# A change to a kernel

A Trainium2 kernel in raw Bass. Each change is traced through the code before it is run; then its result is given, and at the end why.

## The inputs

From the reference program:

~~~python
kernel_name = 'mk_gnn_preln_d2_gnn_r8_d529f2'
~~~

The reference program's inputs, by name, type and shape:

~~~text
x: float32 [6250, 512]
src: int32 [100000]
dst: int32 [100000]
L0_gnn_W: float32 [8, 512, 64]
L0_gnn_att_w: float32 [8, 128]
L1_gnn_norm1_g: float32 [512]
L1_gnn_norm1_b: float32 [512]
L1_gnn_norm2_g: float32 [512]
L1_gnn_norm2_b: float32 [512]
L1_gnn_W_conv: float32 [512, 512]
L1_gnn_b_conv: float32 [512]
L1_gnn_Wq: float32 [512, 512]
L1_gnn_Wk: float32 [512, 512]
L1_gnn_Wv: float32 [512, 512]
L1_gnn_Wo: float32 [512, 512]
L1_gnn_proj: float32 [256, 64]
~~~

## The kernel

This version passes the check below. Parts that the changes do not touch are left out, as marked.

~~~python
from contextlib import ExitStack
import concourse.bass as bass
from concourse import mybir
P = 128
F32 = mybir.dt.float32
BF16 = mybir.dt.bfloat16
I32 = mybir.dt.int32
I16 = mybir.dt.int16
ALU = mybir.AluOpType
ACT = mybir.ActivationFunctionType
AX_X = mybir.AxisListType.X
N = 6250
E = 100000
D = 512
KD = D // P
H, O = 8, 64
TILES = (N + P - 1) // P
LAST = N - (TILES - 1) * P
HO = O + 1
ACC_W = H * HO
ROW_W = ACC_W + H
LN_EPS = 1e-5
KEPS = 1e-6
SLOPE = 0.2
BIG = 1e30
COLS = 1024
# ... lines 27 to 32 stand in the diff
MINOR_MASK = (1 << SHIFT) - 1
KEY_BASE = 0x20000000
NO_NODE = TILES * P + P - 1
PAD_MINOR = 7 << 10
PAD_SPAN = COLS // 4
assert N <= PAD_MINOR and 2 * (P - 1) + PAD_SPAN <= min(N, 1 << 10) and PAD_COLS <= PAD_SPAN
AD_W = 14 * D
assert EDGE_ROWS * EDGE_COLS == E and 2 * PAD_COLS >= LOT - 1 and 2 * TILES <= P and P * COLS == 1 << ALL_BITS
# ... lines 41 to 43 left out
ROWS1 = -(-(E + TILES * (LOT1 - 1)) // COLS)
OFF = 128.0
BATCHES = ROWS // 2
CH = 2 * SB
# ... lines 48 to 59 left out
        self.sem, self.names, self.n = sem, list(names), 0
        self.at = {name: i + 1 for i, name in enumerate(self.names)}
# ... lines 62 to 68 left out
def build(nc, x, src, dst, W0, att_w, norm1_g, norm1_b, norm2_g, norm2_b, W_conv, b_conv, Wq, Wk, Wv, Wo, proj, out):
    with ExitStack() as ctx:
        def sb(name, shape, dt):
            return ctx.enter_context(nc.sbuf_tensor(name, shape, dt))
        def pb(name, shape, dt):
            return ctx.enter_context(nc.psum_tensor(name, shape, dt))
        def sem(name):
            return ctx.enter_context(nc.semaphore(name))
        v, s, g, pet = nc.vector, nc.scalar, nc.gpsimd, nc.tensor
# ... lines 78 to 83 left out
        acc = sb("acc", [P, TILES, ACC_W], F32)
        big = sb("big", [P, BIG_W], F32)
        minorA = sb("minorA", [P, SB, P], I16)
        minorB = sb("minorB", [P, SB, P], I16)
        nodeB = sb("nodeB", [P, SB, P], BF16)
        tables = sb("tables", [P, 2, LOTS, P], I32)
        tileA = tables[0:1, 0, :, :].rearrange("p a r -> p (a r)").rearrange("p (r a) -> p r a", a=LOTS)
        onehot = sb("onehot", [P, 2, SB, P], F32)
        onehotT0 = sb("onehotT0", [P, COLS], BF16)
        nodes_all = sb("nodes_all", [P, 2, COLS], BF16)
        tileB = tables[0:1, 1, :, :].rearrange("p a r -> p (a r)").bitcast(I16).rearrange("p (r b) -> p r b", b=SB)
        tile_of_chunk = nodes_all[0:1, :, :].rearrange("p q c -> p (q c)").bitcast(I32).rearrange("p (r b) -> p r b", b=SB)
        def load_tiles(engine, table, row, first=0):
# ... lines 97 to 100 left out
        ident_wide = sb("ident_wide", [P, P + 1], F32)
        ident, shift_down = ident_wide[:, 1:P + 1], ident_wide[:, 0:P]
        iota_row = sb("iota_row", [P, P], F32)
        iota_col = sb("iota_col", [P, 1], F32)
        iota_pad = sb("iota_pad", [P, PAD_COLS], F32)
        pad_keys = sb("pad_keys", [P, PAD_SPAN], I32)
        ones = sb("ones", [P, H], F32)
        half = sb("half", [P, 2], F32)
        one_b = sb("one_b", [P, 1], BF16)
        part = sb("part", [P, 4], I32)
        padc = sb("padc", [P, 4], F32)
        padi = sb("padi", [P, 2], I32)
# ... lines 113 to 120 stand in the diff
        Wa = sb("Wa", [P, KD, 2 * H], F32)
        stat = sb("stat", [P, 4, TILES], F32)
        idx = sb("idx", [P, 4, SB], I32)
        head_of = sb("head_of", [P, H], F32)
        chunk_of = sb("chunk_of", [P, 2, CH], F32)
        heads = sb("heads", [H, P], F32)
        first_node = sb("first_node", [H, P // 2], F32)
        ident_bf = sb("ident_bf", [P, P], BF16)
        ident_b = ident_bf[:, :]
        small = sb("small", [P, 96], F32)
        def part_of(at, width):
            return big[:, at:at + width]
        rows_flat = part_of(0, SB * D)
        rows2_flat = part_of(SB * D, SB // 2 * D)
        ad_flat = part_of(SB * D + SB // 2 * D, AD_W)
        keys_flat = part_of(SB * D + SB // 2 * D + AD_W, 2 * COLS)
        wk_flat = part_of(SB * D + SB // 2 * D + AD_W + 2 * COLS, 2 * COLS)
        rows = rows_flat.rearrange("p (a b) -> p a b", b=D)
        rows2 = rows2_flat.rearrange("p (a b) -> p a b", b=D)
        keys = keys_flat.rearrange("p (a c) -> p a c", c=COLS)
        wk = wk_flat.rearrange("p (a c) -> p a c", c=COLS)
        onehotT = (onehotT0[:, :], part_of(2 * CH * ROW_W, COLS // 2).bitcast(BF16))
        ring = part_of(0, 2 * CH * ROW_W).rearrange("p (k b w) -> p k b w", k=2, b=CH)
        keyX = keys[:, 0, :]
        wk1, wk2 = wk[:, 0, :], wk[:, 1, :]
        acc_flat = acc[:, :, :].rearrange("p t w -> p (t w)")
        look_flat = look_space[:, :]
        look = look_flat[:, 0:TILES * 3 * H].rearrange("p (t n h) -> p t n h", t=TILES, n=3)
        oh_flat = onehot[:, :, :, :].rearrange("p a b c -> p (a b c)")
        W4 = rows_flat[:, 0:KD * D].rearrange("p (k h o) -> p k h o", k=KD, h=H)
        Wprod = rows_flat[:, KD * D:2 * KD * D].rearrange("p (k h o) -> p k h o", k=KD, h=H)
        attb = oh_flat[:, 0:H * 2 * O].rearrange("p (h a o) -> p h a o", h=H, a=2)
        hbuf = ad_flat[:, 0:2 * D].rearrange("p (a d) -> p a d", a=2)
        hTbuf = ad_flat[:, 2 * D:4 * D].rearrange("p (a d) -> p a d", a=2)
# ... lines 155 to 160 stand in the diff
        mark_rows = joined[:, P:P + SB].bitcast(BF16).rearrange("p (n b) -> p n b", n=2)
        def row_bufs(*places):
            pairs = [place[:, 2 * D * n:2 * D * (n + 1)] for place, count in places for n in range(count)]
            assert len(pairs) % LOTS == 0
            return pairs
        psA = pb("psA", [P, COLS], F32)
# ... lines 167 to 169 left out
        psE = pb("psE", [P, 512], F32)
# ... lines 171 to 173 left out
        weight_ps, ends_ps, carry_ps, scale_ps = (
            [ps[:, at:at + width] for ps in (psD, psE)]
            for at, width in ((0, P), (P, 2 * CH), (P + 2 * CH, 2 * CH), (P + 4 * CH, H)))
        spaces = {"alphas": [alphas[:, :, :].rearrange("p t c -> p (t c)"), 0],
                  "look": [look_flat.bitcast(F32), TILES * 3 * H // 2]}
        def carve(space, width):
            flat, at = spaces[space]
            spaces[space][1] = at + width
            return flat[:, at:at + width]
# ... lines 183 to 190 left out
        ends = carve("look", 2 * CH).rearrange("p (u c) -> p u c", u=2)
# ... lines 192 to 197 left out
        drop = carve("look", 1)
        factor = carve("look", 1)
        late_weights = sb("late_weights", [P, 4 * H], F32)
        factors = carve("look", H)
        for flat, at in spaces.values():
            assert at <= flat.shape[1], (at, flat.shape)
# ... lines 204 to 212 stand in the diff
        counted = sem("counted")
        pads_known = sem("pads_known")
        Wa_ready = sem("Wa_ready")
        var_ready = sem("var_ready")
        rstd_ready = sem("rstd_ready")
        h_ready = sem("h_ready")
# ... lines 219 to 240 left out
        class Sort:
            def __init__(self, name, bufs, ps, copied):
                self.bufs, self.ps, self.copied = bufs, ps, copied
# ... lines 244 to 254 left out
        sortA = Sort("A", keysA, psA[:, :], wk1[:, 0:COLS // 2])
        sortB = Sort("B", keys, psCD[:, 512:512 + COLS], wk1[:, COLS // 2:COLS])
# ... lines 257 to 340 left out
        hsum_ps, hsqsum_ps = psA[:, 0:D], psB[:, 0:D]
# ... lines 342 to 346 left out
        def load_nodes(sp, r, q):
            sp.dma_start(nodes_all[:, q, :], slot_nodes[r, :].broadcast_to([P, COLS])).then_inc(row_loaded[q], 16)
        def load_masks(sp, b):
            sp.dma_start(breaks[:, b.k, 0:P], mask_table[bass.ds(b(P, 0), P), :]).then_inc(masks_in[b.k], 16)
            sp.dma_start(chunk_marks[0:H, b.k, :, :], chunk_table[:, bass.ds(b(CH, 0), CH)].unsqueeze(0)
                         .broadcast_to([H, 2, CH])).then_inc(masks_in[b.k], 16)
        def layer0_sync(sp):
# ... lines 354 to 382 left out
            sp.dma_start(xlast[0:LAST, :], x[(TILES - 1) * P:N, :]).then_inc(x_last, 16)
            def store_x1(i, q):
                sp.wait_ge(x1_ready, i * 4 + (q + 1))
                sp.dma_start(x1_table[bass.ds(i * (4 * P) + q * P, P), :],
                             acc[:, bass.ds(i * 4 + q, 1), 0:D].rearrange("p a d -> p (a d)")).then_inc(x1_stored, 16)
# ... lines 388 to 394 left out
            sp.dma_start(x1_table[(TILES - 1) * P:TILES * P, :], acc[:, TILES - 1, 0:D]).then_inc(x1_stored, 16)
# ... lines 396 to 403 left out
        def layer0_gpsimd(pool):
# ... lines 405 to 423 left out
            def scale_sums(t):
                row = head_cols[:, bass.ds(t, 1), :, 0:O].rearrange("p a h o -> p (a h) o")
                g.tensor_tensor(row, row, maxd[:, bass.ds(t, 1), :].rearrange("p a h -> p (a h)").unsqueeze(2)
                                .broadcast_to([P, H, O]), ALU.mult).then_inc(x_scaled, 1)
# ... lines 428 to 430 left out
        def layer0_scalar(act, link, links):
# ... lines 432 to 488 left out
            s.activation(stat[:, 2, :], var1, ACT.Sqrt, bias=small[:, 0:1]).then_inc(var1_ready, 1)
# ... lines 490 to 536 left out
        def layer0_vector(dve, link, links):
            def make_onehotT(b, q):
                dve.wait_ge(row_loaded[q], b(16, 16))
                wait_count(dve, turned_ps, b(2, q - 1))
                v.tensor_scalar(onehotT[q], nodes_all[:, q, :], iota_col[:, 0:1], None,
                                ALU.is_equal).then_inc(onehotT_ready, 1)
# ... lines 543 to 558 left out
            def carry_runs(b):
# ... lines 560 to 570 left out
                v.tensor_scalar(node_row[0:H, :], iota_row[0:H, :], first_node[:, bass.ds(b(1, 0), 1)], None,
                                ALU.is_equal).then_inc(carry_step, 1)
                dve.wait_ge(carry_step, b(CARRY_STEPS, 3))
                v.tensor_tensor(carries[0:H, 0, :], continues, now[:, 0:CH], ALU.add).then_inc(carry_step, 1)
            def find_tops(b):
# ... lines 576 to 580 left out
                v.tensor_reduce(carry, picked, AX_X, ALU.add).then_inc(top_step, 1)
# ... lines 582 to 587 left out
                v.tensor_tensor(drop[0:H, :], carry[0:H, 0:1], top[0:H, 0:1], ALU.subtract).then_inc(top_step, 1)
                after(6)
                v.tensor_tensor(top, logit, top, ALU.subtract).then_inc(top_step, 1)
            def make_factors(b):
                dve.wait_ge(factor_done, b(1, 1))
                v.scalar_tensor_tensor(factors[0:H, :], ident[0:H, 0:H], factor[0:H, 0:1], ident[0:H, 0:H],
                                       ALU.mult, ALU.subtract).then_inc(factors_ready, 1)
# ... lines 595 to 666 left out
            def row_moments(t):
                dve.wait_ge(x1_ready, t + 1)
                dve.sem_inc(hold, 1)
                v.bn_stats(bnst[:, bass.ds(t, 1), :].rearrange("p a c -> p (a c)"),
                           acc[:, bass.ds(t, 1), 0:D].rearrange("p a d -> p (a d)")).then_inc(normed, 1)
# ... lines 672 to 730 left out
        def layer0_tensor(pe):
# ... lines 732 to 747 left out
            def turn_logits(b):
# ... lines 749 to 753 left out
                pet.matmul(logit_ps, dst_logit, ident, start=False, stop=True).then_inc(logit_done, 1)
# ... lines 755 to 762 left out
            def turn_weights(b):
                pe.wait_ge(weight_done, b(1, 1))
                pet.transpose(weight_ps[b.k], weightT, ident).then_inc(weights_turned, 1)
            def spread_factors(b):
                pe.wait_ge(factors_ready, b(1, 1))
                pet.matmul(scale_ps[b.k], node_row[0:H, :], factors[0:H, :], start=True, stop=True).then_inc(scale_done, 1)
# ... lines 769 to 827 left out
        at = [SCRATCH]
# ... lines 829 to 895 left out
        class Row:
# ... lines 897 to 900 left out
            def turn(self, per, plus):
# ... lines 902 to 967 left out
        def layer1_sync(sp):
# ... lines 969 to 974 left out
            sp.dma_start(bias_rows, row_of(b_conv).broadcast_to([P, D])).then_inc(bc_loaded, 16)
            SPE.wait(sp, "wo")
            for vector, place in ((norm2_g, g2row), (norm2_b, b2row)):
                sp.dma_start(place, row_of(vector).broadcast_to([P, D])).then_inc(g2_loaded, 16)
# ... lines 979 to 1004 left out
            sp.dma_start(out[(TILES - 1) * P:N, :], obuf[0:LAST, 0, :]).then_inc(out_stored[0], 16)
# ... lines 1006 to 1063 left out
        def layer1_scalar(act, link, links, put_indices):
# ... lines 1065 to 1068 left out
            for h in hs:
                if h == 5:
                    act.wait_ge(bn1_step, 4)
                    s.activation(sd_c, var_c, ACT.Sqrt, bias=small[:, 0:1]).then_inc(bn1_sd, 1)
# ... lines 1073 to 1101 left out
            def next_indices(r):
                for u in range(2):
                    act.wait_ge(h_arrived[r.place][u], r.turn(64, 64))
# ... lines 1105 to 1130 left out
            s.activation(sd2, scale2, ACT.Sqrt, bias=small[:, 0:1]).then_inc(bn2_sd, 1)
        def layer1_vector(dve, link, links):
# ... lines 1133 to 1170 left out
            v.tensor_copy(shift_wide, shift_c.unsqueeze(2).broadcast_to([P, KD, P])).then_inc(bn1_shift, 1)
# ... lines 1172 to 1231 left out
            def make_onehot(r):
                v.tensor_tensor(onehot[:, r.q, :, :], node_numbers.unsqueeze(1).broadcast_to([P, SB, P]),
                                nodeB[:, :, bass.ds(r(1, 0), 1)].broadcast_to([P, SB, P]),
                                ALU.is_equal).then_inc(onehot1_ready, 1)
# ... lines 1236 to 1247 left out
            def add_row(r):
                for b in range(SB):
# ... lines 1250 to 1256 left out
                    d = acc[:, bass.ds(tiles[b % 4], 1), 0:D + 1].rearrange("p a d -> p (a d)")
# ... lines 1258 to 1260 left out
            link(v.tensor_scalar(indc, acc[:, :, D], 1.0, None, ALU.min))
            link(v.tensor_scalar(rdeg, acc[:, :, D], 1.0, None, ALU.max))
            link(v.reciprocal(rdeg, rdeg))
            dve.wait_ge(bc_loaded, 16)
            def average(t, q, first=False):
                if not first:
                    dve.wait_ge(aggT_ps, t - 1)
                v.tensor_scalar(aggn[:, q, :], acc[:, bass.ds(t, 1), 0:D].rearrange("p a d -> p (a d)"),
                                rdeg[:, bass.ds(t, 1)], None, ALU.mult).then_inc(aggn_ready, 1)
            def make_y(t, q, loads, first=False):
                y = acc[:, bass.ds(t, 1), 0:D].rearrange("p a d -> p (a d)")
# ... lines 1272 to 1274 left out
                v.scalar_tensor_tensor(y_ps[:, q, :], shift_rows, indc[:, bass.ds(t, 1)], psA[:, q * 512:(q + 1) * 512],
# ... lines 1276 to 1283 left out
            for t in range(NT):
                average(t + 2, t)
                link(make_y(t, t, 16, True))
                v.tensor_tensor(acc[:, t, 0:D], acc[:, t, 0:D], hattn[:, t, :], ALU.add).then_inc(y_ready, 1)
# ... lines 1288 to 1303 left out
            step2(v.tensor_scalar(mean2, psA[:, 0:D], 1.0 / N, None, ALU.mult))
            step2(v.tensor_tensor(shift2, mean2, mean2, ALU.mult))
            step2(v.tensor_scalar(scale2, psA[:, D:2 * D], 1.0 / N, None, ALU.mult))
            step2(v.tensor_tensor(scale2, scale2, shift2, ALU.subtract))
# ... lines 1308 to 1311 left out
            step2(v.tensor_tensor(shift_ps2, b2row, shift2, ALU.subtract))
            def finish(t, q, first=False):
                if not first:
                    dve.wait_ge(out_ready, t - 3)
                v.tensor_tensor(tbuf[:, q, :], acc[:, bass.ds(t, 1), 0:D].rearrange("p a d -> p (a d)"), scale_ps2,
# ... lines 1317 to 1325 left out
        def layer1_tensor(pe):
# ... lines 1327 to 1329 left out
            for k in range(KD):
                for t in range(NT):
                    ins = pet.transpose(psC[:, k * MAXN + t * P:k * MAXN + (t + 1) * P], hA[:, t, k * P:(k + 1) * P], ident)
            done(ins, "hT")
            pe.wait_ge(proj_loaded, 32)
            for t in range(MT):
                ins = pet.transpose(psE[:, t * P:(t + 1) * P], proj_s[:, t, :, :].rearrange("p u d -> p (u d)"), ident)
# ... lines 1337 to 1339 left out
            for w, name in ((Wq_s, "qT"), (Wk_s, "kT")):
                if name == "kT":
                    SACT.wait(pe, "qT")
                for j in range(KD):
                    for k in range(KD):
                        ins = pet.matmul(psC[:, j * MAXN:(j + 1) * MAXN], w[:, k, j * P:(j + 1) * P], hT[:, k, :],
# ... lines 1346 to 1348 left out
            for t, ps in enumerate((psD, psE)):
                for k in range(KD):
                    ins = pet.matmul(ps[:, :], hT[:, k, t * P:(t + 1) * P], Wv_s[:, k, :], start=(k == 0), stop=(k == KD - 1))
                done(ins, f"v{t}")
            SACT.wait(pe, "sq")
            for n in range(2):
                for j in range(KD):
                    for t in range(NT):
                        c = 512 + n * 16 + 4 * j + t
                        at = j * MAXN + t * P
                        ins = pet.matmul(psC[:, c:c + 3:2], (q_squares, k_squares)[n][:, at:at + P], half[:, :],
# ... lines 1360 to 1362 left out
            def half_bank(h):
                return (psA, psB)[h // 2 % 2][:, h % 2 * 512:h % 2 * 512 + 512]
            def features(tT, h, name):
                j, o = h // 2, DH * (h % 2)
                for t in range(NT):
                    ins = pet.matmul(half_bank(h)[:, t * M:(t + 1) * M], tT[o:o + DH, j, t * P:(t + 1) * P],
                                     projT[o:o + DH, :], start=True, stop=True)
                done(ins, f"{name}{h}")
            for h in hs:
                if h == 4:
                    for k in range(2 * KD):
                        ins = pet.matmul(psC[:, k:k + 1], (hsum, hsqsum)[k // KD][:, (k % KD) * P:(k % KD + 1) * P],
# ... lines 1375 to 1382 left out
            for k in range(KD):
                ins = pet.matmul(psE[:, :], shift_wide[:, k, :], Wc_s[:, k, :], start=(k == 0), stop=(k == KD - 1))
            ins.then_inc(bn1_ps, 1)
            SDVE.wait(pe, f"mk{H - 1}")
            done(pet.transpose(psC[0:H, 0:P], mxk, ident), "kmT")
            SDVE.wait(pe, "kmd")
            done(pet.matmul(psC[:, 512:512 + H], ones_mat[0:H, :], kmd[0:H, :], start=True, stop=True), "kmB")
            SACT.wait(pe, f"uk{H - 1}")
            def sum_kv(h):
                SDVE.wait(pe, f"kf{h}")
                SDVE.wait(pe, f"kv{h - 1}" if h >= 1 else "diag")
                for mt in range(MT):
                    c = h % 2 * 256 + mt * (DH + 1)
                    for t in range(NT):
                        ins = pet.matmul(psD[:, c:c + DH + 1], uk[:, h, t, mt * P:(mt + 1) * P], values[:, t, h, :],
# ... lines 1398 to 1402 left out
            for h in hs:
# ... lines 1404 to 1408 left out
                for mt in range(MT):
                    for t in range(NT):
                        c = h % 2 * 512 + mt * MAXN + t * P
                        ins = pet.transpose(psC[:, c:c + P], qf[:, h % 2, t, mt * P:(mt + 1) * P], ident)
# ... lines 1413 to 1425 left out
                for t in range(NT):
                    c = h % 2 * 256 + t * (DH + 1)
                    for mt in range(MT):
                        ins = pet.matmul(psE[:, c:c + DH + 1], qfT[:, h % 2, mt, t * P:(t + 1) * P], kvs[:, h % 2, mt, :],
# ... lines 1430 to 1433 left out
            for k in range(KD):
                for t in range(NT):
                    ins = pet.transpose(psA[:, k * MAXN + t * P:k * MAXN + (t + 1) * P], attn[:, t, k * P:(k + 1) * P], ident)
# ... lines 1437 to 1439 left out
            for t in range(NT):
                for k in range(KD):
                    ins = pet.matmul(psB[:, t * 512:(t + 1) * 512], attnT[:, k, t * P:(t + 1) * P], Wo_s[:, k, :],
# ... lines 1443 to 1445 left out
            done(pet.matmul(psE[:, :], select_last, hattn[:, NT - 1, :], start=True, stop=True), "last")
            def sum_row(r):
                pe.wait_ge(onehot1_ready, r(1, 1))
                for b in range(SB):
                    psum = lot1_sums(r, b)
                    if b % 4 == 0:
                        pe.wait_ge(h_arrived[r.place][b // 4], r.turn(64, 64))
                    pe.wait_ge(lot1_added, r(SB, b + ADD1_CREDIT - 2))
                    pet.matmul(psum[:, 0:D], onehot[:, r.q, b, :], rows_l1[LOTS * r.place + b // 2][:, b % 2 * D:(b % 2 + 1) * D],
                               start=True, stop=True)
                    pet.matmul(psum[:, D:D + 1], onehot_b[:, r.q, b, :], one_b[:, :], start=True, stop=True).then_inc(lot1_ps, 1)
            each_row(pe, 0, sum_row)
            def turn(t, q, first=False):
# ... lines 1459 to 1461 left out
                for k in range(KD):
                    ins = pet.transpose(psC[:, q * 512 + k * P:q * 512 + (k + 1) * P], aggn[:, q, k * P:(k + 1) * P], ident)
                ins.then_inc(aggT_ps, 1)
            def convolve(t, q, first=False):
# ... lines 1466 to 1468 left out
                for k in range(KD):
                    ins = pet.matmul(psA[:, q * 512:(q + 1) * 512], aggT[:, q, k * P:(k + 1) * P], Wc_s[:, k, :],
                                     start=(k == 0), stop=(k == KD - 1))
                ins.then_inc(conv_ps, 1)
            turn(0, 0, True)
            turn(1, 1, True)
            convolve(0, 0, True)
            turn(2, 0)
            convolve(1, 1, True)
            with pe.Fori(1, DENSE_PAIRS) as i:
                for q in range(2):
                    turn(i * 2 + (q + 1), 1 - q)
                    convolve(i * 2 + q, q)
            convolve(TILES - 1, 0)
            pe.wait_ge(y_summed, 2 * TILES)
# ... lines 1484 to 1490 stand in the diff
                sp.dma_start(place[0:EDGE_ROWS, 0:EDGE_COLS].bitcast(I32),
                             edge_end.rearrange("(p c) -> p c", c=EDGE_COLS)).then_inc(keys_loaded, 16)
            for k in range(KD):
                sp.dma_start(W4[:, k, :, :], W0[:, k * P:(k + 1) * P, :].rearrange("h p o -> p h o")).then_inc(w0_loaded, 16)
            sp.dma_start(attb.rearrange("p h a o -> p (h a o)"),
                         att_w.rearrange("h a -> (h a)").rearrange("(u c) -> u c", u=1).broadcast_to([P, H * 2 * O])
                         ).then_inc(w0_loaded, 16)
# ... lines 1498 to 1506 stand in the diff
                    sp.dma_start(feat_table[bass.ds(i * (2 * P) + q * P, P), :], fbuf[:, q, :]).then_inc(feat_stored[q], 16)
            sp.wait_ge(feat_ready, TILES)
            sp.dma_start(feat_table[(TILES - 1) * P:TILES * P, :], fbuf[:, 0, :]).then_inc(feat_stored[0], 16)
            sp.wait_ge(fields, 1)
            sp.dma_start(slot_nodes, oh_flat.bitcast(BF16)[:, 0:COLS]).then_inc(slots_stored, 16)
            sp.wait_ge(masks_ready, 2)
# ... lines 1513 to 1519 left out
        def _(pool):
            c = [0]
            def const(ins, wait=False):
                ins.then_inc(consts, 1)
                c[0] += 1
                if wait:
                    pool.wait_ge(consts, c[0])
            const(g.memset(acc[:, TILES - 1, 0:D], 0.0))
            const(g.memset(ident_wide[:, :], 0.0), wait=True)
            const(g.affine_select(out=ident, in_=ident, compare_op=ALU.not_equal, fill=1.0, base=0,
                                  pattern=[[-1, P]], channel_multiplier=1))
            const(g.iota(part[:, 0:1], [[0, 1]], base=0, channel_multiplier=1))
# ... lines 1532 to 1541 stand in the diff
            assert c[0] == N_CONST
            for q in range(2):
                pool.wait_ge(feat_stored[q], 16 * (DENSE_PAIRS + 1 - q))
            layer0_gpsimd(pool)
        @block.scalar
        def _(act):
            links = [0]
            def link(ins):
                links[0] += 1
# ... lines 1551 to 1569 stand in the diff
                                 accum_out=stat[:, column, t:t + 1]).then_inc(act_link, 1)
                    links[0] += 1
                act.wait_ge(act_link, links[0])
            statistics(ACT.Identity, 0)
            link(s.mul(stat[:, 1, :], stat[:, 0, :], -1.0 / D))
            for t in range(TILES):
                if t >= 2:
                    act.wait_ge(act_link, links[0] - 1)
                s.activation(junk[:, t % 2, :], acc[:, t, 0:D], ACT.Square, bias=stat[:, 1, t:t + 1],
                             accum_out=stat[:, 2, t:t + 1]).then_inc(act_link, 1)
                links[0] += 1
            act.wait_ge(act_link, links[0])
            s.activation(stat[:, 3, :], stat[:, 2, :], ACT.Sqrt, scale=1.0 / D, bias=small[:, 0:1]).then_inc(var_ready, 1)
            act.wait_ge(rstd_ready, 1)
            def make_h(t, q):
                s.activation(hbuf[:, q, :], acc[:, bass.ds(t, 1), 0:D].rearrange("p a d -> p (a d)"), ACT.Relu,
                             scale=stat[:, 3, bass.ds(t, 1)], bias=stat[:, 1, bass.ds(t, 1)]).then_inc(h_ready, 1)
# ... lines 1587 to 1591 left out
            def copy_feat(t, q, stores):
                act.wait_ge(feat_ps, t + 1)
                s.copy(alphas[:, bass.ds(t, 1), :], psE[:, 0:2 * H].rearrange("p (a c) -> p a c", a=1)).then_inc(alphas_kept, 1)
# ... lines 1595 to 1599 left out
                s.copy(fbuf[:, q, 0:ACC_W].rearrange("p (h w) -> p h w", w=HO)[:, :, 0:O],
# ... lines 1601 to 1620 left out
            layer0_scalar(act, link, links)
        @block.vector
        def _(dve):
            links = [0]
            def link(ins):
                links[0] += 1
                ins.then_inc(dve_link, 1)
                dve.wait_ge(dve_link, links[0])
            dve.wait_ge(consts, N_CONST)
            v.memset(ones[:, :], 1.0).then_inc(dve_link, 1)
            v.memset(half[:, :], 0.0).then_inc(dve_link, 1)
            v.tensor_copy(ident_b, ident).then_inc(dve_link, 1)
            links[0] += 3
            dve.wait_ge(dve_link, links[0])
            for u in range(2):
                link(v.memset(half[u * DH:(u + 1) * DH, u:u + 1], 0.5))
            link(v.tensor_scalar(part[:, 2:3], part[:, 0:1], 1, None, ALU.logical_shift_right))
            link(v.tensor_scalar(part[:, 3:4], part[:, 0:1], 1, None, ALU.bitwise_and))
            link(v.tensor_tensor(part[:, 1:2], part[:, 0:1], part[:, 2:3], ALU.bitwise_xor))
            link(v.tensor_scalar(signi[:, 0:1], part[:, 0:1], 1, None, ALU.bitwise_and))
            for k in range(ALL_BITS - ROW_BITS):
                link(v.tensor_scalar(signi[:, k + 1:k + 2], part[:, 1:2], k, 1, ALU.logical_shift_right, ALU.bitwise_and))
            link(v.tensor_scalar(signs[:, :], signi[:, :], -2.0, 1.0, ALU.mult, ALU.add))
            link(v.tensor_scalar(padc[:, 0:1], part[:, 3:4], float(PAD_COLS), None, ALU.mult))
            link(v.tensor_scalar(padc[:, 1:2], part[:, 2:3], float(P), float(P - 1 - NO_NODE), ALU.mult, ALU.add))
            link(v.tensor_scalar(iota_pad[:, :], iota_pad[:, :], padc[:, 0:1], None, ALU.add))
            link(v.tensor_scalar(pad_keys[:, :], pad_keys[:, :], KEY_BASE, None, ALU.bitwise_or))
            link(v.tensor_reduce(head_of[:, :], ident.rearrange("p (c h) -> p h c", h=H), AX_X, ALU.add))
            for u in range(2):
# ... lines 1650 to 1682 stand in the diff
                link(v.tensor_scalar(key.rearrange("p (a c) -> p a c", c=PAD_SPAN),
                                     pad_keys[:, :].unsqueeze(1).broadcast_to([P, COLS // PAD_SPAN, PAD_SPAN]),
                                     NO_NODE << SHIFT, None, ALU.bitwise_or))
                link(v.tensor_scalar(edge_key, major, SHIFT, KEY_BASE, ALU.logical_shift_left, ALU.bitwise_or))
                link(v.tensor_tensor(edge_key, edge_key, minor, ALU.bitwise_or))
            def pad_and_start(srt, turn, lot):
                key, flipped = srt.bufs[:, 0, :], srt.bufs[:, 1, :]
                dve.wait_ge(pads_known, turn)
                link(v.tensor_scalar(padi[:, 0:1], psE[:, 511:512], -1.0, float(1 << ALL_BITS), ALU.mult, ALU.add))
                link(v.tensor_scalar(padi[:, 1:2], padi[:, 0:1], lot - 1, None, ALU.bitwise_and))
                link(v.tensor_copy(padc[:, 2:3], padi[:, 1:2]))
                pads = flipped[:, EDGE_COLS:COLS]
                link(v.tensor_scalar(pads, iota_pad[:, :], padc[:, 2:3], padc[:, 1:2], ALU.is_lt, ALU.mult))
                link(v.tensor_scalar(pads.bitcast(I32), pads, float(NO_NODE), None, ALU.add))
                link(v.tensor_scalar(pads.bitcast(I32), pads.bitcast(I32), SHIFT, None, ALU.logical_shift_left))
                link(v.tensor_tensor(key.bitcast(I32)[:, EDGE_COLS:COLS], pads.bitcast(I32), pad_keys[:, 0:PAD_COLS],
                                     ALU.bitwise_or))
                v.tensor_scalar(flipped, key, signs[:, 0:1], None, ALU.mult).then_inc(srt.step, 1)
                srt.steps += 1
            def stage(srt, j, mirror, source, target):
# ... lines 1703 to 1706 left out
                (a, b), (low, high) = halves(source), halves(target)
# ... lines 1708 to 1713 left out
                v.tensor_tensor(low, a, b, ALU.min).then_inc(srt.step, 1)
                v.tensor_tensor(high, a, b, ALU.max).then_inc(srt.step, 1)
                srt.steps += 2
                srt.at ^= 1
            def flip(srt, m):
                dve.wait_ge(srt.step, srt.steps)
                v.tensor_scalar(srt.bufs[:, srt.at ^ 1, :], srt.bufs[:, srt.at, :],
# ... lines 1721 to 1723 left out
            def sort_rows(srt, first, last):
                for m in range(first, last + 1):
                    for j in range(m - 1, -1, -1):
                        stage(srt, j, j == m - 1 and j > 0, srt.bufs[:, srt.at, :], srt.bufs[:, srt.at ^ 1, :])
                if last == ROW_BITS:
                    flip(srt, ROW_BITS + 1)
            def sort_crossed(srt, n):
# ... lines 1731 to 1733 left out
                for i, j in enumerate(range(ROW_BITS - 1, -1, -1) if n % 2 else range(m - ROW_BITS - 1, -1, -1)):
                    stage(srt, j, False, srt.ps if i == 0 else srt.bufs[:, srt.at, :], srt.bufs[:, srt.at ^ 1, :])
                if n % 2 and m < ALL_BITS:
                    flip(srt, m + 1)
            def sorted_keys_of(srt):
                assert (srt.last_step, srt.last_at) == (srt.steps, srt.at)
                dve.wait_ge(srt.step, srt.steps)
                return srt.bufs[:, srt.at, :], srt.bufs[:, srt.at ^ 1, :]
# ... lines 1742 to 1745 left out
            def slot_fields(sorted_keys, other, minor_t, node_t, tile_t, turns, first):
                bits = sorted_keys.bitcast(I32)
                seg = wk1.bitcast(I32)
                dve.wait_ge(sortB.step, sortB.steps)
                link(v.tensor_scalar(seg, bits, SHIFT, None, ALU.logical_shift_right))
                link(v.tensor_scalar(other.bitcast(I32), bits, MINOR_MASK, None, ALU.bitwise_and))
                link(v.tensor_scalar(other, other.bitcast(I32), float(PAD_MINOR), OFF, ALU.is_ge, ALU.mult))
# ... lines 1753 to 1755 left out
                link(v.tensor_scalar(seg, seg, P - 1, None, ALU.bitwise_and))
                link(v.tensor_tensor(wk2, other, seg, ALU.add))
                if first:
                    dve.wait_ge(Wa_ready, 1)
                    v.tensor_copy(oh_flat.bitcast(BF16)[:, 0:COLS], wk2).then_inc(fields, 1)
                    link(v.tensor_tensor(joined[:, 1:COLS], segment[:, 1:COLS], segment[:, 0:COLS - 1], ALU.is_equal))
                    dve.wait_ge(row_joined, 1)
                    link(v.tensor_tensor(joined[:, 0:1], segment[:, 0:1], psE[:, 0:1], ALU.is_equal))
                    link(v.tensor_scalar(break_rows, joined, BIG, -BIG, ALU.mult, ALU.add))
                    by_chunk = break_rows.rearrange("r (b p) -> r b p", p=P)
                    link(v.tensor_reduce(joined[:, 0:SB], by_chunk[:, :, 1:P], AX_X, ALU.min))
# ... lines 1767 to 1771 left out
                bitsT = psA[:, :].bitcast(I32)
                link(v.tensor_scalar(seg, bitsT, MINOR_MASK, None, ALU.bitwise_and))
                link(v.tensor_scalar(other.bitcast(I32), seg, float(PAD_MINOR), -float(PAD_MINOR), ALU.is_ge, ALU.mult))
                link(v.tensor_tensor(minor_t[:, :, :].rearrange("p b r -> p (b r)"), seg, other.bitcast(I32), ALU.add))
                if first:
                    link(v.tensor_scalar(tile_t.rearrange("p r a -> p a r"),
                                         bitsT[0:1, :].rearrange("p (a two r) -> p a two r", two=2, r=P)[:, :, 0, :],
                                         SHIFT + 7, 63, ALU.logical_shift_right, ALU.bitwise_and))
                    link(v.tensor_scalar(tile_t, tile_t, float(TILES - 1), None, ALU.min))
                else:
                    link(v.tensor_scalar(seg[0:1, :], bitsT[0:1, :], SHIFT + 7, 63, ALU.logical_shift_right, ALU.bitwise_and))
                    link(v.tensor_scalar(seg[0:1, :], seg[0:1, :], float(TILES - 1), None, ALU.min))
                    link(v.tensor_copy(tile_t.rearrange("p r b -> p b r"), seg[0:1, :].rearrange("p (b r) -> p b r", r=P)))
                if first:
                    row0 = count[0:1, :, 0]
                    v.tensor_copy(row0, psB[0:1, 0:P:2]).then_inc(nodes_out, 1)
                    dve.wait_ge(nodes_spread, 1)
                    link(v.tensor_copy(first_node[:, :], psE[0:H, P:P + P // 2]))
# ... lines 1790 to 1799 stand in the diff
                ins = v.tensor_reduce(Wa[:, :, a * H:(a + 1) * H], Wprod, AX_X, ALU.add)
                if a == 0:
# ... lines 1802 to 1810 stand in the diff
            for kind, n in ORDER[:2 * CROSSINGS]:
                if kind == "rows":
                    sort_rows(sortB, *ROW_PARTS[n])
                else:
                    sort_crossed({"A": sortA, "B": sortB}[kind], n)
            kA, other = sorted_keys_of(sortA)
            slot_fields(kA, other, minorA, None, tileA, 1, True)
            v.memset(small[:, 2:3], 0.0).then_inc(slotsA, 1)
            rest = wk2[:, 0:TILES * H].rearrange("p (t h) -> p t h", h=H)
            source = alphas[:, :, 0:H]
            link(v.tensor_copy(look[:, :, 0, :], source))
            link(v.tensor_tensor(rest, source, look[:, :, 0, :], ALU.subtract))
            link(v.tensor_copy(look[:, :, 1, :], rest))
            link(v.tensor_tensor(rest, rest, look[:, :, 1, :], ALU.subtract))
            v.tensor_copy(look[:, :, 2, :], rest).then_inc(look_ready, 1)
            dve.wait_ge(look_ready, 1)
            for kind, n in ORDER[2 * CROSSINGS:]:
                sort_crossed(sortB, n)
            kB, other = sorted_keys_of(sortB)
            slot_fields(kB, other, minorB, nodeB, tileB, 2, False)
            v.memset(small[:, 4:5], 0.0).then_inc(sortB_done, 1)
            layer0_vector(dve, link, links)
        @block.tensor
        def _(pe):
            pe.wait_ge(consts, N_CONST)
            def cross(srt, n):
                step, at = srt.plan[n]
                pe.wait_ge(srt.step, step)
# ... lines 1839 to 1846 stand in the diff
                pe.wait_ge(h_ready, t + 1)
                if t > 0:
                    pe.wait_ge(hT_ready, t)
                for k in range(KD):
                    ins = pet.transpose(psC[:, k * P:(k + 1) * P], hbuf[:, t % 2, k * P:(k + 1) * P], ident)
                ins.then_inc(hT_ps, 1)
            def project(t):
# ... lines 1854 to 1857 left out
                for k in range(KD):
                    pet.matmul(psB[:, q * D:(q + 1) * D], hTbuf[:, q, k * P:(k + 1) * P],
                               W4[:, k, :, :].rearrange("p h o -> p (h o)"), start=(k == 0), stop=(k == KD - 1))
                if t > 0:
                    pe.wait_ge(alphas_kept, t)
                for k in range(KD):
                    ins = pet.matmul(psE[:, 0:2 * H], hTbuf[:, q, k * P:(k + 1) * P], Wa[:, k, :],
# ... lines 1865 to 1872 stand in the diff
            turn_h(1)
            project(0)
            turn_h(2)
            project(1)
            tiles_done = 2
            for (kind, n), tiles in zip(EARLY_CROSSINGS, DENSE_AT):
# ... lines 1879 to 1882 left out
                cross({"A": sortA, "B": sortB}[kind], n)
            assert tiles_done == TILES - 1
            project(TILES - 1)
            def turn_fields(srt, turn):
                pe.wait_ge(srt.step, srt.last_step)
                if turn == 1:
                    pe.wait_ge(row_end, 1)
                    pe.wait_ge(feat_ready, TILES)
                    pet.matmul(psE[:, 0:1], shift_down, segment[:, COLS - 1:COLS], start=True, stop=True).then_inc(row_joined, 1)
                pe.wait_ge(fields, turn)
                for source, target in ((srt.bufs[:, srt.last_at, :], psA), (wk2, psB)):
                    for b in range(SB):
                        ins = pet.transpose(target[:, b * P:(b + 1) * P], source[:, b * P:(b + 1) * P], ident)
                ins.then_inc(fieldsT, 1)
            turn_fields(sortA, 1)
            pe.wait_ge(nodes_out, 1)
            pet.matmul(psE[0:H, P:P + P // 2], ones[0:1, :], count[0:1, :, 0], start=True, stop=True).then_inc(nodes_spread, 1)
            for kind, n in ORDER[2 * CROSSINGS:]:
                cross(sortB, n)
            turn_fields(sortB, 2)
# ... lines 1903 to 1907 left out
def kernel(**inputs):
# ... lines 1909 to 1918 left out
    args.append(nc.dram_tensor("out_0_dram", (N, D), _mybir.dt.float32, kind="ExternalOutput").ap())
# ... lines 1920 to 1922 left out
~~~

## The check

Each version is built for the chip and then run in the instruction-level simulator with its race detector on. The run must end, and the outputs must be finite and agree with the reference within bounds. A version can fail by a data race, a semaphore race, a deadlock, NaN or inf, wrong values, a read of memory that it has not written, or a refusal by the build. The simulator fills memory that was never written with NaN and refuses most reads of bytes that still belong to an earlier tile.

## Change 1, to the kernel above

~~~diff
--- before.py
+++ after.py
@@ -27,6 +27,8 @@
 ROW_BITS = 10
 ALL_BITS = 17
 EDGE_ROWS, EDGE_COLS = 125, 800
+TILE_LOW, TOGETHER = 8, 16
+TILE_HIGH = -(-TILES // TILE_LOW)
 PAD_COLS = COLS - EDGE_COLS
 LOT, LOT1 = 256, P
 SHIFT = 13
@@ -113,8 +115,6 @@
         signi = sb("signi", [P, 8], I32)
         signs = sb("signs", [P, 8], F32)
         count = sb("count", [P, P // 2, 2], F32)
-        edge_sums = sb("edge_sums", [P, TILES + 1], F32)
-        tile_edge = sb("tile_edge", [P, TILES], F32)
         look_space = sb("look_space", [P, TILES * 3 * 2 * H], BF16)
         alphas = sb("alphas", [P, TILES, 2 * H], F32)
         maxd = sb("maxd", [P, TILES, H], F32)
@@ -155,6 +155,14 @@
         fbuf = ad_flat[:, 4 * D:4 * D + 2 * ROW_W].rearrange("p (a d) -> p a d", a=2)
         junk = ad_flat[:, 4 * D + 2 * ROW_W:6 * D + 2 * ROW_W].rearrange("p (a d) -> p a d", a=2)
         keysA = ad_flat[:, 6 * D + 2 * ROW_W:6 * D + 2 * ROW_W + 2 * COLS].rearrange("p (a c) -> p a c", c=COLS)
+        marks = part_of(KD * D, EDGE_COLS * (TILE_HIGH + TILE_LOW) // 2)
+        high_marks, low_marks = (
+            marks[0:EDGE_ROWS, at * EDGE_COLS // 2:(at + width) * EDGE_COLS // 2].bitcast(BF16).rearrange(
+                "p (n a c) -> p n a c", a=width, c=TOGETHER)
+            for at, width in ((0, TILE_HIGH), (TILE_HIGH, TILE_LOW)))
+        own_product = oh_flat[0:TILE_HIGH * TOGETHER, H * 2 * O:H * 2 * O + P].rearrange("p (b c) -> p b c", c=TOGETHER)
+        same_edge, high_of, found = (oh_flat[:, H * 2 * O + at:H * 2 * O + at + width]
+                                     for at, width in ((P, TOGETHER), (P + TOGETHER, TILE_LOW), (P + TOGETHER + TILE_LOW, TILE_LOW)))
         segment = rows2_flat[:, 0:COLS]
         joined = rows2_flat[:, COLS:2 * COLS]
         break_rows = segment.bitcast(BF16)[:, 0:COLS]
@@ -204,9 +212,10 @@
         consts = sem("consts")
         keys_loaded = sem("keys_loaded")
         w0_loaded = sem("w0_loaded")
-        x_loaded = sem("x_loaded")
-        edges_known = sem("edges_known")
-        edges_summed = sem("edges_summed")
+        x_loaded = [sem("x_loaded%d" % n) for n in range(5)]
+        count_cleared = sem("count_cleared")
+        ends_marked = sem("ends_marked")
+        ends_crossed = sem("ends_crossed")
         dve_link = sem("dve_link")
         act_link = sem("act_link")
         pool_link = sem("pool_link")
@@ -1484,7 +1493,7 @@
             for n, total in enumerate((ysum, ysum2)):
                 ins = pet.matmul(psA[:, n * 512:(n + 1) * 512], ones_mat, total, start=True, stop=True)
             ins.then_inc(total_ps, 1)
-        N_CONST = 13
+        N_CONST = 11
         @block.sync
         def _(sp):
             for edge_end, place in ((src, wk1), (dst, wk2)):
@@ -1498,9 +1507,9 @@
             sp.wait_ge(keys_loaded, 32)
             for a in range(0, TILES - 1, 12):
                 sp.dma_start(acc[:, a:a + 12, 0:D],
-                             x[a * P:(a + 12) * P, :].rearrange("(t p) d -> p t d", p=P)).then_inc(x_loaded, 16)
+                             x[a * P:(a + 12) * P, :].rearrange("(t p) d -> p t d", p=P)).then_inc(x_loaded[a // 12], 16)
             sp.wait_ge(consts, N_CONST)
-            sp.dma_start(acc[0:LAST, TILES - 1, 0:D], x[(TILES - 1) * P:N, :]).then_inc(x_loaded, 16)
+            sp.dma_start(acc[0:LAST, TILES - 1, 0:D], x[(TILES - 1) * P:N, :]).then_inc(x_loaded[4], 16)
             with sp.Fori(0, DENSE_PAIRS) as i:
                 for q in range(2):
                     sp.wait_ge(feat_ready, i * 2 + (q + 1))
@@ -1532,10 +1541,8 @@
             const(g.iota(iota_pad[:, :], [[1, PAD_COLS]], base=0, channel_multiplier=0,
                          allow_small_or_imprecise_dtypes=True))
             const(g.iota(pad_keys[:, :], [[1, PAD_SPAN]], base=PAD_MINOR, channel_multiplier=2))
-            const(g.iota(tile_edge[:, :], [[-P, TILES]], base=0, channel_multiplier=0, allow_small_or_imprecise_dtypes=True))
             const(g.iota(iota_row[:, :], [[1, P]], base=0, channel_multiplier=0, allow_small_or_imprecise_dtypes=True))
             const(g.iota(iota_col[:, :], [[0, 1]], base=0, channel_multiplier=1, allow_small_or_imprecise_dtypes=True))
-            const(g.memset(rows2[:, :, :], 0.0))
             const(g.memset(fbuf, 1.0))
             const(g.memset(one_b[:, :], 1.0))
             const(g.memset(small[:, 0:1], LN_EPS))
@@ -1551,19 +1558,10 @@
                 ins.then_inc(act_link, 1)
                 act.wait_ge(act_link, links[0])
             act.wait_ge(consts, N_CONST)
-            act.wait_ge(edges_known, 4)
-            act.wait_ge(keys_loaded, 32)
-            ends = wk2[0:EDGE_ROWS, 0:EDGE_COLS].bitcast(I32)
-            sides = junk.bitcast(BF16)
-            for j in range(1, TILES):
-                if j >= 3:
-                    act.wait_ge(edges_summed, j - 2)
-                s.activation(sides[0:EDGE_ROWS, j % 2, 0:EDGE_COLS], ends, ACT.Sign, bias=tile_edge[0:EDGE_ROWS, j:j + 1],
-                             accum_out=edge_sums[0:EDGE_ROWS, j:j + 1]).then_inc(edges_summed, 1)
-            act.wait_ge(edges_summed, TILES - 1)
-            act.wait_ge(x_loaded, 16 * 5)
             def statistics(function, column):
                 for t in range(TILES):
+                    if t % 12 == 0:
+                        act.wait_ge(x_loaded[t // 12], 16)
                     if t >= 2:
                         act.wait_ge(act_link, links[0] - 1)
                     s.activation(junk[:, t % 2, :], acc[:, t, 0:D], function,
@@ -1650,33 +1648,39 @@
                 link(v.tensor_reduce(chunk_of[:, u, :], ident.rearrange("p (c h) -> p c h", h=H), AX_X, ALU.add))
             link(v.tensor_copy(heads[:, :].rearrange("p (c h) -> p c h", h=H),
                                ident[0:H, 0:H].unsqueeze(1).broadcast_to([H, CH, H])))
-            link(v.memset(edge_sums[:, :], 0.0))
-            v.memset(edge_sums[0:EDGE_ROWS, 0:1], float(EDGE_COLS)).then_inc(edges_known, 1)
-            v.memset(edge_sums[0:EDGE_ROWS, TILES:TILES + 1], -float(EDGE_COLS)).then_inc(edges_known, 1)
-            v.tensor_scalar(tile_edge[:, :], tile_edge[:, :], 0.5, None, ALU.add).then_inc(edges_known, 1)
-            v.memset(count[:, :, :], 0.0).then_inc(edges_known, 1)
-            dve.wait_ge(edges_known, 4)
+            link(v.tensor_reduce(same_edge, ident.rearrange("p (n c) -> p c n", c=TOGETHER), AX_X, ALU.add))
+            link(v.tensor_reduce(high_of, ident.rearrange("p (a c) -> p a c", c=TOGETHER), AX_X, ALU.add))
+            v.memset(count[:, :, :], 0.0).then_inc(count_cleared, 1)
+            dve.wait_ge(count_cleared, 1)
             raw_src, raw_dst = (w[0:EDGE_ROWS, 0:EDGE_COLS].bitcast(I32) for w in (wk1, wk2))
-            def count_sources():
-                key = sortA.bufs[:, 0, :].bitcast(I32)[0:EDGE_ROWS, 0:EDGE_COLS]
-                tile_of = sortA.bufs[0:EDGE_ROWS, 1, :].bitcast(BF16)[:, 0:EDGE_COLS]
-                link(v.tensor_scalar(key, raw_src, P.bit_length() - 1, None, ALU.logical_shift_right))
-                link(v.tensor_copy(tile_of, key))
-                thrown = sortA.bufs[:, 0, :].bitcast(BF16).rearrange("p (a c) -> p a c", a=2)
-                for j in range(TILES):
-                    if j >= 2:
-                        dve.wait_ge(dve_link, links[0] - 1)
-                    v.tensor_scalar(thrown[0:EDGE_ROWS, j % 2, 0:EDGE_COLS], tile_of, float(j), None, ALU.is_equal, ALU.add,
-                                    accum_out=count[0:EDGE_ROWS, j, 0:1]).then_inc(dve_link, 1)
-                    links[0] += 1
-                dve.wait_ge(dve_link, links[0])
-                v.tensor_copy(count[:, :, 1:2], count[:, :, 0:1]).then_inc(counted, 1)
-            def count_destinations():
-                dve.wait_ge(edges_summed, TILES - 1)
-                dve.wait_ge(pads_known, 1)
-                link(v.tensor_tensor(count[:, 0:TILES, 0], edge_sums[:, 0:TILES], edge_sums[:, 1:TILES + 1], ALU.subtract))
-                link(v.tensor_scalar(count[:, 0:TILES, 0], count[:, 0:TILES, 0], 0.5, None, ALU.mult))
-                v.tensor_copy(count[:, :, 1:2], count[:, :, 0:1]).then_inc(counted, 1)
+            def split_tiles(srt, node):
+                whole = srt.bufs[:, 0, :].bitcast(I32)[0:EDGE_ROWS, 0:EDGE_COLS]
+                high, low = (srt.bufs[0:EDGE_ROWS, 1, n * EDGE_COLS // 2:(n + 1) * EDGE_COLS // 2].bitcast(BF16) for n in range(2))
+                link(v.tensor_scalar(whole, node, 10, None, ALU.logical_shift_right))
+                link(v.tensor_copy(high, whole))
+                link(v.tensor_scalar(whole, node, 7, TILE_LOW - 1, ALU.logical_shift_right, ALU.bitwise_and))
+                link(v.tensor_copy(low, whole))
+                return high, low
+            def mark_tiles(high, low, turn):
+                if turn > 1:
+                    dve.wait_ge(ends_crossed, turn - 1)
+                for field, marked, width in ((high, high_marks, TILE_HIGH), (low, low_marks, TILE_LOW)):
+                    for a in range(width):
+                        v.tensor_scalar(marked[:, :, a, :], field.rearrange("p (n c) -> p n c", c=TOGETHER), float(a), None,
+                                        ALU.is_equal).then_inc(ends_marked, 1)
+            def count_tiles(turn):
+                dve.wait_ge(ends_crossed, turn)
+                rows_of = TILE_HIGH * TOGETHER
+                link(v.tensor_tensor(own_product, psE[0:rows_of, 0:P].rearrange("p (b c) -> p b c", c=TOGETHER),
+                                     same_edge[0:rows_of, :].unsqueeze(1).broadcast_to([rows_of, TILE_LOW, TOGETHER]), ALU.mult))
+                link(v.tensor_reduce(found[0:rows_of, :], own_product, AX_X, ALU.add))
+                if turn > 1:
+                    dve.wait_ge(pads_known, turn - 1)
+                for n in range(2):
+                    v.tensor_tensor(count[0:rows_of, :, n].rearrange("p (a b) -> p a b", b=TILE_LOW),
+                                    found[0:rows_of, :].unsqueeze(1).broadcast_to([rows_of, TILE_LOW, TILE_LOW]),
+                                    high_of[0:rows_of, :].unsqueeze(2).broadcast_to([rows_of, TILE_LOW, TILE_LOW]),
+                                    ALU.mult).then_inc(counted, 1)
             def edge_keys(srt, major, minor):
                 key = srt.bufs[:, 0, :].bitcast(I32)
                 edge_key = key[0:EDGE_ROWS, 0:EDGE_COLS]
@@ -1790,10 +1794,17 @@
                 else:
                     link(v.tensor_copy(node_t[:, :, :].rearrange("p b r -> p (b r)"), psB[:, :]))
             dve.wait_ge(keys_loaded, 32)
-            count_sources()
+            source_fields = split_tiles(sortA, raw_src)
+            mark_tiles(*source_fields, 1)
+            destination_fields = split_tiles(sortB, raw_dst)
             edge_keys(sortA, raw_src, raw_dst)
             edge_keys(sortB, raw_dst, raw_src)
+            mark_tiles(*destination_fields, 2)
+            count_tiles(1)
             pad_and_start(sortA, 1, LOT)
+            sort_rows(sortA, 1, 4)
+            count_tiles(2)
+            pad_and_start(sortB, 2, LOT1)
             dve.wait_ge(w0_loaded, 16 * 5)
             for a in range(2):
                 link(v.tensor_tensor(Wprod, W4, attb[:, :, a, :].unsqueeze(1).broadcast_to([P, KD, H, O]), ALU.mult))
@@ -1802,9 +1813,7 @@
                     link(ins)
                 else:
                     ins.then_inc(Wa_ready, 1)
-            sort_rows(sortA, 1, 6)
-            count_destinations()
-            pad_and_start(sortB, 2, LOT1)
+            sort_rows(sortA, 5, 6)
             sort_rows(sortA, 7, ROW_BITS - 1)
             wait_rstd()
             sort_rows(sortA, ROW_BITS, ROW_BITS)
@@ -1839,8 +1848,15 @@
                 for b in range(SB):
                     ins = pet.transpose(srt.ps[:, b * P:(b + 1) * P], srt.bufs[:, at, b * P:(b + 1) * P], ident)
                 ins.then_inc(srt.turned, 1)
+            def cross_marks(turn):
+                pe.wait_ge(ends_marked, turn * (TILE_HIGH + TILE_LOW))
+                for n in range(EDGE_COLS // TOGETHER):
+                    ins = pet.matmul(psE[0:TILE_HIGH * TOGETHER, 0:P], high_marks[:, n, :, :].rearrange("p a c -> p (a c)"),
+                                     low_marks[:, n, :, :].rearrange("p b c -> p (b c)"), start=(n == 0),
+                                     stop=(n == EDGE_COLS // TOGETHER - 1))
+                ins.then_inc(ends_crossed, 1)
             def count_pads(turn):
-                pe.wait_ge(counted, turn)
+                pe.wait_ge(counted, 2 * turn)
                 pet.matmul(psE[:, 511:512], count[:, :, :].rearrange("p a b -> p (a b)"), ones[:, 0:1],
                            start=True, stop=True).then_inc(pads_known, 1)
             def turn_h(t):
@@ -1865,8 +1881,9 @@
                                      start=(k == 0), stop=(k == KD - 1))
                 ins.then_inc(feat_ps, 1)
             pe.sem_inc(lot_ps, RING_CREDIT)
-            count_pads(1)
-            count_pads(2)
+            for turn in (1, 2):
+                cross_marks(turn)
+                count_pads(turn)
             pe.wait_ge(Wa_ready, 1)
             pe.wait_ge(sortB.step, 1)
             turn_h(0)
~~~

### Trace

1. Hunks in order.
   - Constants: TILE_LOW=8, TOGETHER=16, TILE_HIGH=ceil(49/8)=7.
   - edge_sums and tile_edge are removed.
   - New views of `big` (marks, high_marks, low_marks) and of `oh_flat` (own_product, same_edge, high_of, found).
   - x_loaded becomes five semaphores. count_cleared, ends_marked and ends_crossed are new.
   - N_CONST goes from 13 to 11.
   - The x loads increment x_loaded[0..4].
   - Pool drops the tile_edge iota and the rows2 memset.
   - ACT drops the Sign counting, and statistics waits per group of 12 tiles.
   - DVE gets split_tiles, mark_tiles and count_tiles, with two increments of counted per turn.
   - The DVE main order changes: sortB's padding moves before Wa, and sort_rows(sortA,1,6) is split.
   - PE gets cross_marks into psE[0:112,0:128], and count_pads waits for 2*turn.

2. Marks extent. rows_flat is big[0:4096], rows2_flat is 4096:6144, and ad_flat is 6144:13312. marks starts at 2048 and is 800*15/2=6000 wide, so it ends at 8048, which is ad_flat offset 1904. It covers Wprod, rows2, hbuf and most of hTbuf. fbuf starts at ad offset 2048, so the Pool memset of fbuf is clear. junk starts at 3104 and keysA at 4128, both clear. W4 holds 0:2048, clear. The bf16 counts are 5600=50*7*16 and 6400=50*8*16.

3. Can Wprod or hbuf be written while PE still reads marks? DVE writes Wprod after count_tiles(2), which has `dve.wait_ge(ends_crossed, turn)` with 2. ACT writes hbuf after `act.wait_ge(rstd_ready, 1)`. `wait_rstd()`'s body is not printed, but its call follows that same wait on DVE. The printed order covers both.

4. oh_flat is 2048 wide. attb uses 0:1024, own_product 1024:1152, same_edge 1152:1168, high_of 1168:1176, found 1176:1184. All are disjoint. same_edge sums ident over n, giving 1 where p%16==c. high_of gives 1 where p//16==a. Both are written over 128 partitions under link before use.

5. Arithmetic. The matmul gives rows (a,c) and columns (b,c'), summed over 125 partitions and 50 groups. Keeping c==c' and reducing gives found[p,b]. count[p,8a+b,n] = found*high_of. Summing over p gives each tile's count. Rows 112:128 of count stay 0 from the memset, which count_cleared orders. Indices reach 55 for a≤6, and a=7 writes zeros up to 63, inside P//2=64. 0/1 marks are exact in bf16 and accumulate in fp32. start is true only at n=0, so the group is a plain accumulation.

6. Fields. split_tiles writes slot 1, columns 0:400 and 400:800, viewed as 800 bf16 each, every step linked. edge_keys writes slot 0 only, so the fields survive until mark_tiles(2). pad_and_start(sortA) overwrites slot 1 after ends_crossed≥1, which needs ends_marked≥15, so the first marks have read it. The same holds for sortB with ends_crossed≥2.

7. Semaphores.
   - ends_marked: 15 after turn 1. Turn 2's increments come only after `dve.wait_ge(ends_crossed, 1)`, so the wait for 15 is met by turn 1 alone, and 30 by both.
   - counted: 2, then 4. Turn 2's increments follow `pads_known` ≥ 1.
   - Deadlock: PE cross 1, DVE mark 2, DVE count 1, PE pads 1, PE cross 2, DVE count 2, PE pads 2. Each step has its predecessor, so no cycle appears.

8. count reuse. Turn 2 overwrites count after waiting for pads_known 1, when the first count_pads matmul has finished reading. This closes.

9. x loads. t%12==0 gives t=0,12,24,36,48, hence indices 0..4, each at 16. The loads increment a//12=0..3 and the last load [4]. ACT then reads only loaded tiles. Column 2's Square pass follows all of those waits.

10. Pool constants: exactly two const calls are gone, so 11 matches. The zeroed rows2 is lost. segment and joined have printed writers, at least in part, but other readers of rows2 before the ring are in omitted lines, so nothing is claimed there.

11. psE bank. psE is [P,512] F32, 2 KiB per partition, one bank. PE's program is cross_marks(1), count_pads(1), cross_marks(2), count_pads(2). DVE's is mark 2, count_tiles(1), pad_and_start(sortA). count_tiles(1)'s read of psE[0:112,0:128] is linked before counted, so PE's column-511 matmul is ordered after it. After that matmul raises pads_known to 1, what holds PE before cross_marks(2)?

12. The only wait there is `pe.wait_ge(ends_marked, turn * (TILE_HIGH + TILE_LOW))`, that is 30. In DVE order mark_tiles(2) precedes count_tiles(1), so its increments do not depend on the later padding read. PE therefore starts 50 matmuls into psE[0:112,0:128] without any wait on the padding code.

13. At the same time DVE leaves `dve.wait_ge(pads_known, turn)` with turn 1 and runs `v.tensor_scalar(padi[:, 0:1], psE[:, 511:512], ...)`. The read spans all 128 partitions, so it shares quadrants 0 to 3 with the matmul output. Does anything order it with cross_marks(2)? Its completion raises dve_link, on which PE does not wait. sortA.step rises at the end of pad_and_start, and PE has no wait on it at this point. Nothing orders the pair.

14. The bytes are disjoint: column 511 is rewritten only by count_pads(2), which needs counted≥4, and that follows the read. The bank is the same. The Trainium skill's PSUM page says a TensorE write and a VectorE read in one bank and quadrant collide even at different columns, and asks for guarding by bank. Both sides are released by the same event, the completion of count_pads(1), so overlap is likely as well as unordered.

15. Turn 2's comparable read is guarded. After count_pads(2) PE waits `pe.wait_ge(sortB.step, 1)`, which pad_and_start(sortB)'s last instruction raises, before project writes psE. In the old code the second psE writer, count_pads(2), waited for counted 2, raised after pad_and_start(sortA) in DVE order. The new order removes that protection for turn 1.

16. Weighing. Layout, arithmetic, counts and semaphore thresholds hold. The unordered psE pair, cross_marks(2) against the padi read, exists on every schedule and comes early. The rows2 memset is a lesser unknown. The forecast is a PSUM bank conflict reported by the race detector.

Verdict before the run: it fails with a data race (chance of passing: 13 in 100).

### Result

The version failed with a data race.

~~~text
PsumBankConflict: PSUM bank conflict (core 0): DVE READ(psE) and the earlier PE WRITE(psE) both use PSUM bank 7, partitions 0-31, and nothing orders them: the earlier instruction is PE instruction #70 and engine DVE is only synchronized with PE instructions through #51.
Prior Instruction I-6629 :  PE Matmult out=[dt.float32@psE_set:[[512, 112], [1, 128]]] in=[dt.bfloat16@big_set+12000:[[34816, 125], [1, 128]], dt.bfloat16@big_set+6112:[[34816, 125], [1, 112]]] start_tensor_calc=False stop_tensor_calc=False tile_size=(128, 128) tile_position=(0, 0) 
Current Instruction I-3062 : DVE TensorScalarPtr wait:S[pads_known]>=1 out=[dt.int32@padi_set:[[2, 128], [1, 1]]] in=[dt.float32@psE_set+511:[[512, 128], [1, 1]], -1, 131072] op0=AluOpType.mult reverse0=False op1=AluOpType.add reverse1=False apply_transpose=False is_tensor_scalar_addr=False is_scalar_tensor_tensor=False is_tensor_tensor_scan=False negate_second_output=False  update:S[dve_link]++1
~~~

## Trying a fix

Step 13 found it. DVE's `psE+511` read is synchronised with PE through #51, which is `count_pads(1)` after 50 matmuls; #70 is the nineteenth matmul of `cross_marks(2)`, offset 12000. PE must wait for `sortA.step`, raised after that read; turn 2 already waits for `sortB.step`.

~~~diff
--- before.py
+++ after.py
@@ -1883,4 +1883,6 @@
             pe.sem_inc(lot_ps, RING_CREDIT)
             for turn in (1, 2):
+                if turn > 1:
+                    pe.wait_ge(sortA.step, 1)
                 cross_marks(turn)
                 count_pads(turn)
~~~

The first `sortA.step` increment follows the linked read of `padi`, so PE enters the second crossing only afterwards. `pad_and_start(sortA, 1, LOT)` needs only turn 1 from PE and precedes `count_tiles(2)`, so no wait cycle forms. Later `sortA.step` increments likely follow the first through waits in `stage`. Space totals and counts stay unchanged. The lost clearing of `rows2` could still expose an unwritten read in left-out lines, which is the main remaining risk. Chance of passing: 85 in 100.

The patched version passed the check.

The passing run confirms that the wait removes the reported conflict and builds no wait cycle; the patched version was not run on a chip. It cures the fault with slightly more order than needed: turn 2's matmuls now wait through the rest of `pad_and_start(sortA, 1, LOT)`. Moving `mark_tiles(*destination_fields, 2)` after that call would order the pair too; that was not run. The forecast guessed at `stage`'s left-out lines.

## Why change 1 failed

The rule, that the accesses of two engines be ordered, is per bank × 32-partition quadrant, different columns included, as the Trainium skill's PSUM page gives it.

By that page a chip overlap raises an error and can spoil the read, here the pad count; it gives a smaller share of wrong data for a small read.

The trace in hindsight. The verdict was right. Steps 11 to 13 decided it; step 14's bank rule and step 15's account of the lost order hold.

Step 14 is false in "Both sides are released by the same event, the completion of count_pads(1)". Only DVE waits on `pads_known`; PE waits on `ends_marked` 30, which does not depend on it, so that event does not release PE.

Step 3 leaned on the unprinted body of `wait_rstd()`. Step 10 left the removed `rows2` memset open; the patched version lacks it too, so in the simulator nothing needed those zeros. That pass also supports the simulated layout and counting of steps 2 to 9.

To carry over. When a change adds an access to a PSUM bank that another engine also reads or writes, or moves the producer of such an access's wait earlier, check that one of the two waits for the other to complete wherever they share a bank and a 32-partition quadrant, whatever the columns.
